# A change to a kernel

A Trainium2 kernel in raw Bass. Each change is traced through the code before it is run; then its result is given, and at the end why.

## The inputs

From the reference program:

~~~python
kernel_name = 'mk_conv_preact_d2_conv_nchw512_r2_c85ee6'
~~~

The reference program's inputs, by name, type and shape:

~~~text
x: float32 [16, 256, 32, 32]
L0_conv_negative_dict: float32 [256, 256]
L1_conv_norm_g: float32 [256]
L1_conv_norm_b: float32 [256]
L1_conv_in_proj_w: float32 [256, 64]
L1_conv_conv_w: float32 [128, 4]
L1_conv_conv_b: float32 [128]
L1_conv_x_proj_w: float32 [36, 128]
L1_conv_dt_proj_w: float32 [128, 4]
L1_conv_dt_proj_b: float32 [128]
L1_conv_A_log: float32 [128, 16]
L1_conv_D_param: float32 [128]
L1_conv_out_proj_w: float32 [64, 128]
L1_conv_proj_w: float32 [256, 256]
L1_conv_proj_b: float32 [256]
L1_conv_skip_scale: float32 [1]
~~~

## The kernel

This version passes the check below. Parts that the changes do not touch are left out, as marked.

~~~python
from contextlib import ExitStack
import concourse.bass as bass
from concourse import mybir
ALU = mybir.AluOpType
ACT = mybir.ActivationFunctionType
F32 = mybir.dt.float32
BF16 = mybir.dt.bfloat16
U32 = mybir.dt.uint32
P = 128
NB = 16
CH = 256
NJ = CH // P
L = 1024
HALF = 512
NC = 4
DM = CH // NC
NS = 16
NU = 16
RING = 4
# ... lines 20 to 22 left out
WORDS = 256
PAD = 3
# ... lines 25 to 80 stand in the diff
            continue
        names.append(name)
    return names
# ... lines 84 to 90 stand in the diff
        return [(SINGLE[name], (name, 0))]
    if name.startswith("a_sim") or name == "a_norm1":
        return []
    if name.startswith("c_proj"):
        return [(int(name[-1]), (name, 0))]
    return [(0 if "mean" in name else 1, (name, 0))]
SETUP_USES = [(0, "dtw"), (1, "pb")] + [(i % 2, ("word", i)) for i in range(4)]
STATS = ["mean0", "square0", "mean1", "square1"]
# ... lines 99 to 105 stand in the diff
    def __init__(self):
        self.at, self.count = {}, {}
        self.note("pro", SETUP_USES + [u for n in A_ALL for u in bank_use(n, 0)]
                  + [u for n in PREP_ALL for u in bank_use(n, NC - 1)])
# ... lines 110 to 116 stand in the diff
            self.at[kind, key] = (bank, n[bank])
            n[bank] += 1
        self.count[kind] = n
    def __call__(self, kind, b, key):
        bank, place = self.at[kind, key]
        before = 0
        if kind != "pro":
            before = self.count["pro"][bank]
        if kind in (LOOP, LAST, "tail"):
# ... lines 126 to 128 left out
        if kind in (LAST, "tail"):
            before += self.count[LOOP][bank] * (NB - 2)
# ... lines 131 to 141 stand in the diff
        def sb(name, shape, dt=F32):
            return ctx.enter_context(nc.sbuf_tensor(name, shape, dt))
        def ps(name, shape):
            return ctx.enter_context(nc.psum_tensor(name, shape, F32))
        def sem(name):
            return ctx.enter_context(nc.semaphore(name))
        ub = ps("ub", [P, 2, L])
        yp = ps("yp", [P, 2, HALF])
        mb = ps("mb", [P, 2, HALF])
# ... lines 151 to 153 left out
        xc = sb("xc", [P, 2, L])
        zz = sb("zz", [P, 2, L])
        b_all = sb("b_all", [P, 2, L])
        c_all = sb("c_all", [P, 2, L])
        state = sb("state", [P, RING, L])
        xs = sb("xs", [P, NC, L + PAD + 1])
        e_x = sb("e_x", [P, L])
        e_z = sb("e_z", [P, L])
# ... lines 162 to 167 stand in the diff
        xt = sb("xt", [P, NJ, L])
        gt = sb("gt", [P, NJ, L])
# ... lines 170 to 186 left out
        col = sb("col", [P, N_COLS])
        a_neg = sb("a_neg", [P, NS])
# ... lines 189 to 201 stand in the diff
        idb = sb("idb", [P, P], BF16)
        oneb = sb("oneb", [P, P], BF16)
# ... lines 204 to 217 left out
        taps_f = ym[:, 0, P:3 * P].rearrange("p (k d) -> p k d", k=2)
        s_w = sem("weights_in")
        s_x = sem("x_in")
        s_xs = [sem(f"xs_in{c}") for c in range(NC)]
        s_x2st = sem("x2_stored")
        s_x2ld = sem("x2_back")
        s_out = sem("out_stored")
        m_full = [sem(f"shared_full{i}") for i in range(2)]
        m_free = [sem(f"shared_free{i}") for i in range(2)]
# ... lines 227 to 229 left out
        bx_done = sem("bx_multiplied")
        decayed = sem("decay_ready")
        scanned = sem("scanned")
        gated = sem("state_times_c")
        summed = sem("y_summed")
        y_taken = sem("y_gated")
# ... lines 236 to 247 left out
        dt_one = sem("dt_exp_plus_one")
# ... lines 249 to 255 stand in the diff
        p_newton = [sem(f"pool_newton{g}") for g in range(2)]
# ... lines 257 to 282 left out
        def hold_here(eng):
            eng.sem_inc(passed, 1)
        block = ctx.enter_context(nc.Block())
        @block.sync
        def _(sp):
            def await_(sem_, value):
                if not isinstance(value, int) or value > 0:
# ... lines 290 to 297 stand in the diff
            for dst, src in loads:
                sp.dma_start(dst, src).then_inc(s_w, 16)
            def load_chunk(c, t, kind, b):
                await_(xn_done, NJ * t + c // 2 + 1)
                after = (c + 1) % NC
                if kind != "pro" and not (kind == FIRST and after == 0):
                    for q in range(2):
                        bank, use = banks(kind, b, (f"post_out{q}", after))
                        await_(m_free[bank], use)
                src = xn[DM * (c % 2):DM * (c % 2) + DM, c // 2, :]
                sp.dma_start(xs[0:DM, c, PAD:PAD + L], src).then_inc(s_xs[c], 16)
                sp.dma_start(xs[DM:P, c, PAD + 1:PAD + 1 + L], src).then_inc(s_xs[c], 16)
            def store_x2(t):
                await_(x2_done, NJ * (t + 1))
                sp.dma_start(x2_v[t], xt[:]).then_inc(s_x2st, 16)
            def store_dt(m, par):
                await_(dt_copied, 2 * m + 2)
# ... lines 315 to 320 stand in the diff
                await_(scanned, n - RING + 1)
                if g == 0:
                    await_(s_dtst, 48 * (4 * b + c + 1))
                src = dt_s[c % 2, 8 * g:8 * g + 8, :].partition_broadcast(NS)
                dst = dtb[:, k, :]
                sp.dma_start(dst, src).then_inc(s_dtb[k], 16)
            def do(name, kind, b, c=0):
                t = b + 1
                if name == "x2_back":
                    await_(s_x2st, 16 * b)
                    sp.dma_start(res[:], x2_v[b - 1]).then_inc(s_x2ld, 16)
                elif name == "out":
                    for q in range(2):
                        bank, use = banks(kind, b, (f"c_proj1{q}", 0))
                        await_(m_free[bank], use)
# ... lines 336 to 341 stand in the diff
                    await_(a_sqd[1], NJ * t)
                    await_(s_x2st, 16 * t)
                    sp.dma_start(xt[:], x_v[t]).then_inc(s_x, 16)
# ... lines 345 to 350 left out
            def turn(kind, b):
                for c in range(NC):
                    for g in range(NU):
# ... lines 354 to 356 left out
                        ahead_c, ahead_g = divmod(NU * c + g + RING, NU)
                        if ahead_c < NC:
                            load_unit(b, ahead_c, ahead_g)
                        elif kind != LAST:
                            load_unit(b + 1, 0, ahead_g)
            store_x2(0)
# ... lines 363 to 368 stand in the diff
            turn(FIRST, 0)
            with sp.Fori(1, NB - 1) as b:
# ... lines 371 to 374 left out
            do("out_wait", "tail", NB)
        @block.gpsimd
        def _(pool):
            def chain(sem_, before):
                n = [0]
                def link(ins):
                    n[0] += 1
                    ins.then_inc(sem_, 1)
                    pool.wait_ge(sem_, before + n[0])
                    hold_here(pool)
                return link
            def do(name, kind, b, c):
                m = 4 * b + c + 1
                par = (c + 1) % 2
# ... lines 389 to 454 left out
                else:
                    h = int(name[-1])
                    tile, own, s_rs, done, t = ((gt, "a", al_rs, al_n, b + 1) if name[0] == "a"
# ... lines 458 to 460 left out
                    pool.wait_ge(m_free[bank], use)
                    for j in range(NJ):
                        v = tile[:, j, h * HALF:(h + 1) * HALF]
                        last = pool.tensor_tensor(v, v, rs[:, h, :], ALU.mult)
                    last.then_inc(done, 1)
# ... lines 466 to 472 stand in the diff
            def turn(kind, b):
                for c in range(NC):
# ... lines 475 to 480 left out
            pool.memset(xs[:, :, 0:PAD + 1], 0.0).then_inc(su_mem, 1)
# ... lines 482 to 493 left out
        def _(act):
            def rsqrt(dst, tmp, src, eps, ln_done, ln_count, done):
                act.activation(tmp, src, ACT.Ln, bias=eps).then_inc(ln_done, 1)
                act.wait_ge(ln_done, ln_count)
                return act.activation(dst, tmp, ACT.Exp, scale=-0.5).then_inc(done, 1)
            def sigmoid(e, clamped, ln_done, done, m):
# ... lines 500 to 502 left out
                act.activation(e, e, ACT.Exp, scale=-1.0).then_inc(done, 1)
            def do(name, kind, b, c):
                m = 4 * b + c + 1
                par = (c + 1) % 2
                t = b + 1
# ... lines 508 to 514 stand in the diff
                    act.activation(xc[:, par, cut], mb[:, bank, :], ACT.Identity,
                                   bias=col[:, C_CONVB + h:C_CONVB + h + 1]).then_inc(m_free[bank], 1)
                elif name.startswith("prep_z"):
                    at_least(act, y_taken, m - 1)
                    bank, use = banks(kind, b, (name, c))
                    act.wait_ge(m_full[bank], use)
                    act.activation(e_z[:, cut], mb[:, bank, :], ACT.Exp, scale=-1.0).then_inc(z_pre, 1)
                    act.activation(zz[:, par, cut], mb[:, bank, :], ACT.Copy).then_inc(m_free[bank], 1)
# ... lines 523 to 526 left out
                elif name.startswith("prep_raw"):
                    bank, use = banks(kind, b, (name, c))
                    act.wait_ge(m_full[bank], use)
                    act.activation(e_x[:, cut], mb[:, bank, :], ACT.Abs, bias=col[:, C_DTB + h:C_DTB + h + 1]).then_inc(dt_abs, 1)
                    act.activation(rl[:, cut], mb[:, bank, :], ACT.Relu,
                                   bias=col[:, C_DTB + h:C_DTB + h + 1]).then_inc(m_free[bank], 1)
                elif name in ("prep_dt0", "prep_dt1"):
                    at_least(act, s_dtst, 48 * m)
# ... lines 535 to 556 stand in the diff
                elif name == "prep_dt_one":
# ... lines 558 to 625 left out
            def turn(kind, b):
                for c in range(NC):
                    for g in range(NU):
                        ahead_c, ahead_g = divmod(NU * c + g + 1, NU)
# ... lines 630 to 633 left out
                        for j in (2 * g, 2 * g + 1):
# ... lines 635 to 641 stand in the diff
            last.then_inc(su_act, 1)
# ... lines 643 to 647 left out
            for name in ("a_gs00", "a_gs01", "a_rstd0", "a_affine00", "a_affine01", "a_rn", "a_oht0", "a_oht1",
# ... lines 649 to 656 stand in the diff
            with act.Fori(1, NB - 1) as b:
# ... lines 658 to 662 left out
        def _(dve):
            def chain(sem_, before):
                n = [0]
                def link(ins):
                    n[0] += 1
                    ins.then_inc(sem_, 1)
                    dve.wait_ge(sem_, before + n[0])
                    hold_here(dve)
                return link
            def do(name, kind, b, c):
                m = 4 * b + c + 1
# ... lines 674 to 694 stand in the diff
                        scalar=col[lo:lo + DM, C_SKIP:C_SKIP + 1], in1=mb[lo:lo + DM, bank, :],
                        op0=ALU.mult, op1=ALU.add).then_inc(m_free[bank], 1)
                elif name.startswith("prep_u"):
                    h = int(name[-1])
                    cut = slice(h * HALF, (h + 1) * HALF)
                    bank, use = banks(kind, b, (f"prep_dt{h}", c))
                    dve.wait_ge(dt_copied, 2 * m + h + 1)
                    dve.tensor_tensor(u[:, par, cut], mb[:, bank, :], xc[:, par, cut], ALU.mult).then_inc(m_free[bank], 1)
                elif name.startswith("a_stat"):
# ... lines 704 to 708 left out
                    link = chain(v_stat[g], 4 * t + 2 * j)
# ... lines 710 to 755 left out
                elif name.startswith("c_out"):
                    h, mm = int(name[-2]), int(name[-1])
                    cut = slice(h * HALF, (h + 1) * HALF)
# ... lines 759 to 773 left out
                elif name[2:5] == "ctr":
                    h = int(name[-1])
                    src, dst, own, s_sq, tt = ((gt, gt, "a", al_sq, t) if name[0] == "a"
                                               else (ym, cd, "c", cl_sq, b - 1))
                    bank0, use0 = banks(kind, b, (f"{own}_mean{h}", 0))
                    dve.wait_ge(m_full[bank0], use0)
# ... lines 780 to 783 left out
                    last.then_inc(m_free[bank0], 1)
# ... lines 785 to 791 stand in the diff
            def scan(b, c, g):
                n = 64 * b + 16 * c + g
# ... lines 794 to 800 stand in the diff
                for c in range(NC):
# ... lines 802 to 808 left out
            link = chain(su_dve, 0)
# ... lines 810 to 816 stand in the diff
                    here, there = slice(a * TURN, (a + 1) * TURN), slice((1 - a) * TURN, (2 - a) * TURN)
                    dve.tensor_tensor(wtap[:, 1, k, here], w_in_f[:, there], taps_f[:, k, there], ALU.mult)
            dve.tensor_scalar(ncb[:], col[:, C_CONVB:C_CONVB + 2], -1.0, None, ALU.mult)
            link(dve.tensor_copy(word_hml[:, 0, :, :], word_f))
            dve.sem_inc(su_pe_ready, 1)
# ... lines 822 to 831 left out
            dve.sem_inc(su_words, 1)
            dve.wait_ge(m_full[0], 1)
            link(dve.tensor_copy(wdt[:].rearrange("p h d -> p (h d)"), mb[:, 0, 0:2 * P]))
            dve.sem_inc(m_free[0], 1)
            dve.wait_ge(m_full[1], 1)
# ... lines 837 to 843 stand in the diff
                bank, use = banks("pro", -1, ("word", i))
                dve.wait_ge(m_full[bank], use)
                link(dve.tensor_copy(wordn_t[:, j, k * P:(k + 1) * P], mb[:, bank, 0:P]))
                dve.sem_inc(m_free[bank], 1)
            dve.sem_inc(su_done, 1)
# ... lines 849 to 861 left out
        def _(pe):
            def enter(kind, b, key):
                bank, use = banks(kind, b, key)
                at_least(pe, m_free[bank], use - 1)
                return bank
            def do(name, kind, b, c):
                m = 4 * b + c + 1
                cm = (c + 1) % NC
                bm = b + 1 if c == NC - 1 else b
                par = (c + 1) % 2
                t = b + 1
                h = int(name[-1]) if name[-1] in "01" else 0
                cut = slice(h * HALF, (h + 1) * HALF)
                if name.startswith("prep_xc"):
                    pe.wait_ge(s_xs[cm], 32 * (bm + 1))
                    bank = enter(kind, b, (name, c))
                    for k in range(2):
                        first = PAD - 2 * k + h * HALF
# ... lines 880 to 910 stand in the diff
                    pe.matmul(mb[:, bank, 0:2 * NJ], grp[:], gs[:].rearrange("p a j -> p (a j)"),
                              start=True, stop=True).then_inc(m_full[bank], 1)
# ... lines 913 to 933 left out
                elif name.startswith("a_turn"):
# ... lines 935 to 937 left out
                    dst = mb[:, bank, :].bitcast(BF16).rearrange("p (k t) -> p k t", k=2)
# ... lines 939 to 951 left out
                elif name.startswith("a_word"):
# ... lines 953 to 958 left out
                    last.then_inc(m_full[bank], 1)
                elif name.startswith("c_proj"):
                    h, mm = int(name[-2]), int(name[-1])
# ... lines 962 to 968 stand in the diff
                    if name[0] == "a":
# ... lines 970 to 974 left out
                    bank = enter(kind, b, (name, 0))
                    for j in range(NJ):
# ... lines 977 to 986 stand in the diff
                    last = pe.matmul(ub[:, g % 2, h * HALF:(h + 1) * HALF], spr[lo:lo + 32, g % 4, :],
                                     u[lo:lo + 32, c % 2, h * HALF:(h + 1) * HALF], start=True, stop=True)
                last.then_inc(ub_full, 1)
            def sum_states(b, c, g):
# ... lines 991 to 1008 stand in the diff
                            spread_u(b + 1, 0, 0)
                        for name in plan(PE_SEQ, PE_BATCH, kind, c, 2 * g):
# ... lines 1011 to 1015 left out
                        elif kind != FIRST:
# ... lines 1017 to 1030 stand in the diff
            for i in range(4):
                k, j = divmod(i, 2)
                bank = enter("pro", -1, ("word", i))
                pe.transpose(mb[:, bank, 0:P], word_q[:, k, j * P:(j + 1) * P], idf[:]).then_inc(m_full[bank], 1)
            pe.wait_ge(su_done, 1)
            for name in A_ALL:
# ... lines 1037 to 1042 stand in the diff
                turn(LOOP, b)
# ... lines 1044 to 1050 stand in the diff
    import numpy as np
    import concourse.bacc as _bacc
    from concourse.bass_utils import run_bass_kernel_spmd as _run
    g = {k.replace("L1_conv_", ""): np.asarray(v) for k, v in inputs.items()}
    def both(a):
        return np.stack([a, np.roll(a, TURN, axis=0)], axis=1)
    x_proj = g["x_proj_w"]
    cols = np.concatenate([
# ... lines 1059 to 1065 stand in the diff
    for k in range(2):
        w_taps[:DM, k] = taps[3 - 2 * k]
# ... lines 1068 to 1075 left out
            spread[p, v] = place + 8 * v == p % 32
# ... lines 1077 to 1086 stand in the diff
        "group_mean": np.kron(np.eye(P // 8, dtype=np.float32), np.full((8, 8), 0.125, np.float32)),
        "spread": spread, "gather": gather,
# ... lines 1089 to 1091 left out
    for name, a in arrays.items():
        a = np.ascontiguousarray(a)
        named[f"in_{name}"] = a
        args.append(nc.dram_tensor(f"in_{name}", a.shape, mybir.dt.from_np(a.dtype), kind="ExternalInput").ap())
# ... lines 1096 to 1099 left out
~~~

## The check

Each version is built for the chip and then run in the instruction-level simulator with its race detector on. The run must end, and the outputs must be finite and agree with the reference within bounds. A version can fail by a data race, a semaphore race, a deadlock, NaN or inf, wrong values, a read of memory that it has not written, or a refusal by the build. The simulator fills memory that was never written with NaN and refuses most reads of bytes that still belong to an earlier tile. The race detector takes semaphore waits and drains, with what follows from them, as order. Queue order serves between TensorE's matmuls and transposes, except in the row-tile case below; on another engine it does not order a compute instruction's write after an earlier compute instruction's read, whatever the distance. It also counts as data races, when nothing orders them, two engines on one PSUM bank and 32-partition quadrant, reads included; two matmuls from different row tiles of one tiling mode into one bank and quadrant; and two Pool instructions in which different Q7 cores both read or both write the same 16 partitions, the cores being counted from each operand's start partition. A wait on an engine's compute instruction covers its earlier compute instructions. Most reads of SBUF or PSUM bytes last written under another tensor's name are refused, padding included.

## Change 1, to the kernel above

~~~diff
--- before.py
+++ after.py
@@ -25,56 +25,55 @@
 LN_EPS = 1e-5
 GN_EPS = 1e-5
 E_MAX = float(2.0 ** 60)
-C_CONVB, C_DTB, C_ALOG, C_G, C_B, C_PB, C_SKIP, N_COLS = 0, 2, 4, 20, 22, 24, 26, 27
+C_CONVB, C_DTB, C_ALOG, C_G, C_B, C_PB, C_SKIP, C_GT, N_COLS = 0, 2, 4, 20, 22, 24, 26, 27, 29
 TURN = 64
 def at_least(eng, sem, value):
     if isinstance(value, int) and value <= 0:
         return
     eng.wait_ge(sem, value)
-PE_SEQ = {4: ["prep_xc0"], 5: ["prep_xc1"], 7: ["post_out0"], 8: ["post_out1"], 12: ["prep_raw0"], 13: ["prep_raw1"],
-          18: ["prep_dt0"], 19: ["prep_dt1"], 20: ["prep_b0"], 21: ["prep_b1"], 22: ["prep_c0"], 23: ["prep_c1"],
-          24: ["prep_z0"], 25: ["prep_z1"]}
-ACT_SEQ = {5: ["prep_xc0"], 6: ["prep_xc1"], 8: ["prep_sig_x"], 13: ["prep_raw0"], 14: ["prep_raw1"],
-           15: ["prep_dt_exp", "prep_dt_one"], 16: ["prep_dt_ln"], 19: ["prep_dt0"], 20: ["prep_dt1"],
-           21: ["prep_b0"], 22: ["prep_b1"], 23: ["prep_c0"], 24: ["prep_c1"], 25: ["prep_z0"], 26: ["prep_z1"],
-           27: ["prep_ready"], 30: ["prep_sig_z"]}
-DVE_SEQ = {4: ["post_gate"], 8: ["post_skip0"], 9: ["post_skip1"], 20: ["prep_u0"], 21: ["prep_u1"]}
-POOL_SEQ = {6: ["prep_clamp_x"], 10: ["prep_silu_x"], 16: ["prep_dd"], 28: ["prep_clamp_z"], 31: ["prep_silu_z"]}
-SP_SEQ = {22: ["prep_store"]}
-PE_BATCH = {(0, 9): ["a_group0"], (0, 26): ["a_norm0", "a_norm1", "a_sim00", "a_sim01"], (0, 28): ["a_sim10", "a_sim11"],
-            (0, 29): ["a_sim20", "a_sim21"], (0, 30): ["a_sim30", "a_sim31"],
-            (1, 0): ["c_mean0", "c_square0"], (1, 3): ["c_mean1", "c_square1"], (1, 9): ["c_proj00"], (1, 10): ["c_proj01"],
-            (1, 11): ["a_turn0", "a_turn1"], (1, 14): ["a_keep0", "a_word00"], (1, 15): ["a_word01", "a_keep1"],
-            (1, 16): ["a_word10", "a_word11"], (1, 26): ["c_proj10"], (1, 27): ["c_proj11"], (1, 28): ["a_group1"],
-            (2, 10): ["a_mean0", "a_square0"], (2, 14): ["a_mean1", "a_square1"]}
-ACT_BATCH = {(0, 4): ["a_gs00"], (0, 6): ["a_gs01"], (0, 12): ["a_rstd0"], (0, 17): ["a_affine00"], (0, 18): ["a_affine01"],
-             (0, 27): ["a_rn"], (0, 28): ["c_sq0"], (0, 29): ["c_sq1"],
-             (1, 1): ["c_msq0"], (1, 3): ["c_rs0", "c_msq1"], (1, 5): ["c_rs1"],
-             (1, 11): ["a_oht0"], (1, 12): ["a_oht1"], (1, 25): ["a_gs10"], (1, 27): ["a_gs11"], (2, 0): ["a_rstd1"],
-             (2, 4): ["a_affine10"], (2, 7): ["a_affine11"], (2, 11): ["a_msq0"], (2, 13): ["a_rs0"], (2, 15): ["a_msq1"],
-             (2, 17): ["a_rs1"], (2, 24): ["a_xn0"], (2, 25): ["a_xn1"]}
-DVE_BATCH = {(0, 3): ["a_stat00"], (0, 5): ["a_stat01"], (0, 10): ["a_gm0"],
+PE_SEQ = {3: ["post_d"], 5: ["prep_xc0"], 6: ["prep_xc1"], 14: ["prep_raw0"], 15: ["prep_raw1"], 16: ["prep_bc"],
+          19: ["prep_part0"], 20: ["prep_dt0"], 21: ["prep_part1"], 22: ["prep_dt1"], 24: ["prep_z"]}
+ACT_SEQ = {6: ["prep_xc0"], 7: ["prep_xc1"], 9: ["prep_sig_x"], 15: ["prep_raw0"], 16: ["prep_raw1"],
+           17: ["prep_dt_exp", "prep_dt_one"], 18: ["prep_dt_ln", "prep_bc0", "prep_bc1"], 21: ["prep_dt0"], 23: ["prep_dt1"],
+           25: ["prep_z0"], 26: ["prep_z1"], 28: ["prep_sig_z"]}
+DVE_SEQ = {4: ["post_gate"], 22: ["prep_u0"], 24: ["prep_u1"]}
+POOL_SEQ = {8: ["prep_clamp_x"], 10: ["prep_silu_x"], 18: ["prep_dd"], 28: ["prep_clamp_z"], 31: ["prep_silu_z"]}
+SP_SEQ = {20: ["prep_bc_store"], 23: ["prep_bc_load"], 24: ["prep_store"]}
+PE_BATCH = {(0, 8): ["post_out"], (0, 10): ["a_group0"], (0, 26): ["a_norm0", "a_norm1"], (0, 27): ["a_sim00", "a_sim01"],
+            (0, 28): ["a_sim10", "a_sim11"], (0, 29): ["a_sim20", "a_sim21"], (0, 30): ["a_sim30", "a_sim31"],
+            (1, 0): ["c_mean0"], (1, 1): ["c_square0"], (1, 7): ["c_mean1"], (1, 8): ["c_square1"],
+            (1, 9): ["a_turn0", "a_turn1"], (1, 10): ["post_out"], (1, 11): ["a_keep0", "a_word00"],
+            (1, 12): ["a_word01", "a_keep1"], (1, 13): ["a_word10", "a_word11"], (1, 23): ["a_group1"],
+            (1, 25): ["c_proj00"], (1, 26): ["c_proj01"], (1, 28): ["c_proj10"], (1, 29): ["c_proj11"],
+            (2, 0): ["a_mean0"], (2, 1): ["a_square0"], (2, 8): ["post_out"], (2, 11): ["a_mean1"], (2, 12): ["a_square1"],
+            (3, 8): ["post_out"]}
+ACT_BATCH = {(0, 6): ["a_gs00"], (0, 8): ["a_gs01"], (0, 13): ["a_rstd0"], (0, 19): ["a_affine00"], (0, 20): ["a_affine01"],
+             (0, 27): ["a_rn"], (0, 29): ["c_sq0"], (0, 30): ["c_sq1"],
+             (1, 2): ["c_msq0"], (1, 4): ["c_rs0"], (1, 8): ["c_msq1"], (1, 10): ["a_oht0", "a_oht1"], (1, 11): ["c_rs1"],
+             (1, 20): ["a_gs10"], (1, 21): ["a_gs11"], (1, 27): ["a_rstd1"], (1, 30): ["a_affine10"], (1, 31): ["a_affine11"],
+             (2, 2): ["a_msq0"], (2, 4): ["a_rs0"], (2, 13): ["a_msq1"], (2, 14): ["a_rs1"], (2, 19): ["a_xn0"], (2, 20): ["a_xn1"]}
+DVE_BATCH = {(0, 5): ["a_stat00"], (0, 7): ["a_stat01"], (0, 9): ["post_skip0"], (0, 10): ["post_skip1"], (0, 11): ["a_gm0"],
              (0, 28): ["a_pick0", "a_idx0"], (0, 29): ["a_pick1", "a_idx1"], (0, 30): ["a_pick2", "a_idx2"],
-             (0, 31): ["a_pick3", "a_idx3"], (1, 2): ["c_var0", "c_ctr0"], (1, 4): ["c_var1", "c_ctr1"],
-             (1, 10): ["c_out00"], (1, 11): ["c_out01"], (1, 15): ["a_keep0", "a_mix00"], (1, 16): ["a_mix01", "a_keep1"],
-             (1, 17): ["a_mix10", "a_mix11"], (1, 24): ["a_stat10"], (1, 26): ["a_stat11"], (1, 27): ["c_out10"],
-             (1, 28): ["c_out11"], (1, 29): ["a_gm1"], (2, 12): ["a_var0", "a_ctr0"], (2, 16): ["a_var1", "a_ctr1"]}
-POOL_BATCH = {(0, 10): ["a_mom0"], (0, 12): ["a_newton0"], (0, 20): ["a_squares"], (0, 22): ["a_xg0"], (0, 24): ["a_xg1"],
-              (0, 30): ["a_hot0", "a_hot1"], (1, 0): ["a_hot2", "a_hot3"], (1, 4): ["c_scale0"], (1, 8): ["c_scale1"],
-              (1, 20): ["a_x20"], (1, 22): ["a_x21"], (1, 30): ["a_mom1"], (2, 2): ["a_newton1"],
-              (2, 14): ["a_scale0"], (2, 18): ["a_scale1"]}
-SP_BATCH = {(0, 0): ["x_in", "x2_back"], (0, 12): ["xs3"], (1, 28): ["x2_store"], (1, 30): ["out"], (2, 10): ["out_wait"],
-            (2, 27): ["xs0", "xs1"], (3, 12): ["xs2"]}
+             (0, 31): ["a_pick3", "a_idx3"], (1, 3): ["c_var0", "c_ctr0"], (1, 9): ["c_var1", "c_ctr1"],
+             (1, 11): ["post_skip0", "post_skip1"], (1, 12): ["a_keep0", "a_mix00"], (1, 13): ["a_mix01", "a_keep1"],
+             (1, 14): ["a_mix10", "a_mix11"], (1, 19): ["a_stat10"], (1, 20): ["a_stat11"], (1, 25): ["a_gm1"],
+             (1, 26): ["c_out00"], (1, 27): ["c_out01"], (1, 29): ["c_out10"], (1, 30): ["c_out11"],
+             (2, 3): ["a_var0", "a_ctr0"], (2, 9): ["post_skip0"], (2, 10): ["post_skip1"], (2, 13): ["a_var1", "a_ctr1"],
+             (3, 9): ["post_skip0"], (3, 10): ["post_skip1"]}
+POOL_BATCH = {(0, 12): ["a_mom0"], (0, 14): ["a_newton0"], (0, 22): ["a_squares"], (0, 24): ["a_xg0"], (0, 26): ["a_xg1"],
+              (0, 30): ["a_hot0", "a_hot1"], (1, 0): ["a_hot2", "a_hot3"], (1, 4): ["c_scale0"], (1, 12): ["c_scale1"],
+              (1, 16): ["a_x20"], (1, 17): ["a_x21"], (1, 26): ["a_mom1"], (1, 28): ["a_newton1"],
+              (2, 4): ["a_scale0"], (2, 16): ["a_scale1"]}
+SP_BATCH = {(0, 0): ["x_in", "x2_back"], (0, 12): ["xs3"], (1, 21): ["x2_store"], (1, 31): ["out"], (2, 10): ["out_wait"],
+            (2, 22): ["xs0", "xs1"], (3, 12): ["xs2"]}
 FIRST, LOOP, LAST = "first", "loop", "last"
 def plan(seq_plan, batch_plan, kind, c, j):
     names = []
-    for name in seq_plan.get(j, []):
+    for name in seq_plan.get(j, []) + batch_plan.get((c, j), []):
         if name.startswith("post") and kind == FIRST and c == 0:
             continue
         if name.startswith("prep") and kind == LAST and c == NC - 1:
             continue
-        names.append(name)
-    for name in batch_plan.get((c, j), []):
         if kind == FIRST and (name in ("x2_back", "out", "out_wait") or name.startswith("c_")):
             continue
         if kind == LAST and (name.startswith("a_") or name in ("x_in", "x2_store", "xs0", "xs1", "xs2")):
@@ -84,7 +83,14 @@
 SINGLE = {"a_group0": 0, "a_norm0": 0, "a_sim00": 1, "a_sim10": 0, "a_sim20": 1, "a_sim30": 0,
           "a_turn0": 0, "a_turn1": 1, "a_keep0": 0, "a_word00": 1, "a_word01": 0, "a_keep1": 1,
           "a_word10": 0, "a_word11": 1, "a_group1": 0}
+PAIRED = ("prep_bc", "prep_z", "post_out")
 def bank_use(name, c):
+    if name in PAIRED:
+        return [(h, (f"{name}{h}", c)) for h in range(2)]
+    if name.startswith("prep_dt") or name == "post_d":
+        return []
+    if name.startswith("prep_part"):
+        return [(int(name[-1]), (f"prep_dt{name[-1]}", c))]
     if name.startswith(("prep", "post")):
         return [(int(name[-1]), (name, c))]
     if name in SINGLE:
@@ -99,7 +105,8 @@
 A_ALL = (["a_group0", "a_norm0", "a_norm1"] + [f"a_sim{i}{k}" for i in range(4) for k in range(2)]
          + ["a_turn0", "a_turn1", "a_keep0", "a_word00", "a_word01", "a_keep1", "a_word10", "a_word11", "a_group1"]
          + ["a_" + w for w in STATS])
-PREP_ALL = [f"prep_{w}{h}" for w in ("xc", "raw", "dt", "b", "c", "z") for h in range(2)]
+PREP_ALL = ["prep_xc0", "prep_xc1", "prep_raw0", "prep_raw1", "prep_bc", "prep_part0", "prep_dt0", "prep_part1", "prep_dt1",
+            "prep_z"]
 C_STATS = ["c_" + w for w in STATS]
 C_PROJ = [f"c_proj{h}{m}" for h in range(2) for m in range(NJ)]
 class Banks:
@@ -110,7 +117,7 @@
         for kind in (FIRST, LOOP, LAST):
             self.note(kind, [u for c in range(NC) for j in range(SEQ_STEPS)
                              for n in plan(PE_SEQ, PE_BATCH, kind, c, j) for u in bank_use(n, c)])
-        self.note("tail", [u for n in ["post_out0", "post_out1"] + C_STATS + C_PROJ for u in bank_use(n, 0)])
+        self.note("tail", [u for n in ["post_out"] + C_STATS + C_PROJ for u in bank_use(n, 0)])
     def note(self, kind, uses):
         n = [0, 0]
         for bank, key in uses:
@@ -131,11 +138,12 @@
         if kind == "tail":
             before += self.count[LAST][bank]
         return bank, before + place + 1
-def build(nc, x, words, cols, w_in, w_z, w_taps, w_b, w_c, w_dt, w_xdt, w_out, w_proj,
+def build(nc, x, words, cols, w_in, w_z, w_taps, w_bc, w_dt, w_xdt, w_out, w_proj,
           iota, ident_f, ident_b, ident_neg, diag_d, group_mean, spread, gather, out):
     x_v = x.rearrange("b (j p) h w -> b p j (h w)", p=P)
     out_v = out.rearrange("b (j p) h w -> b p j (h w)", p=P)
     x2_v = nc.dram_tensor("x2_scratch", (NB, P, NJ, L), F32).ap()
+    bc_s = nc.dram_tensor("bc_scratch", (2, 2 * NS, L), F32).ap()
     dt_s = nc.dram_tensor("dt_scratch", (2, P, L), F32).ap()
     banks = Banks()
     with ExitStack() as ctx:
@@ -162,6 +170,7 @@
         rl = sb("rl", [P, L])
         ll = sb("ll", [P, L])
         yy = sb("yy", [P, L])
+        bcs = sb("bcs", [DM, HALF])
         ym = sb("ym", [P, NJ, L])
         cd = sb("cd", [P, NJ, L])
         res = sb("res", [P, NJ, L])
@@ -189,13 +198,12 @@
         ncb = sb("ncb", [P, 2])
         pb2 = sb("pb2", [P, NJ])
         wtap = sb("wtap", [P, 2, 2, P])
-        wz = sb("wz", [DM, 2, P])
-        wb = sb("wb", [P, 2, P])
-        wc = sb("wc", [P, 2, P])
+        wz = sb("wz", [P, P])
+        wbc = sb("wbc", [P, 2, 2 * NS])
         wdt4 = sb("wdt4", [4, 2, 2, P])
         wdt = sb("wdt", [P, 2, P])
         wo = sb("wo", [P, 2, DM])
-        wp = sb("wp", [P, NJ, CH])
+        wp = sb("wp", [P, 2, NJ, CH])
         idf = sb("idf", [P, P])
         nidf = sb("nidf", [P, P])
         dd = sb("dd", [P, 2, P])
@@ -249,7 +257,10 @@
         dt_less = sem("dt_exp_rounded")
         dt_ln = sem("dt_ln")
         dt_copied = sem("dt_copied")
-        seq_ready = sem("sequence_ready")
+        bc_copied = sem("bc_copied")
+        s_bcst = sem("bc_stored")
+        s_ball = sem("b_broadcast")
+        s_call = sem("c_broadcast")
         v_stat = [sem(f"dve_stat{g}") for g in range(2)]
         a_gsd = [sem(f"moments_ready{g}") for g in range(2)]
         p_mom = [sem(f"pool_moments{g}") for g in range(2)]
@@ -290,8 +301,8 @@
                     sp.wait_ge(sem_, value)
                     hold_here(sp)
             loads = [(col[:], cols), (word_f, words.rearrange("(k p) c -> p k c", p=P)), (w_in_f, w_in),
-                     (taps_f, w_taps), (wz[:], w_z), (wb[:], w_b), (wc[:], w_c), (wdt4[:, 0, :, :], w_dt), (wdt4[:, 1, :, :], w_xdt),
-                     (wo[:], w_out), (wp[:], w_proj.rearrange("(j p) o -> p j o", p=P)), (idf[:], ident_f),
+                     (taps_f, w_taps), (wz[:], w_z), (wbc[:], w_bc), (wdt4[:, 0, :, :], w_dt), (wdt4[:, 1, :, :], w_xdt),
+                     (wo[:], w_out), (wp[:], w_proj), (idf[:], ident_f),
                      (idb[:], ident_b), (nidf[:], ident_neg), (dd[:], diag_d), (grp[:], group_mean), (spr[:], spread),
                      (gat[:], gather), (iot[:], iota)]
             sp.dma_start(xt[:], x_v[0]).then_inc(s_x, 16)
@@ -315,6 +326,18 @@
                 sp.dma_start(dt_s[par, :, 0:HALF], dt[:, 0:HALF]).then_inc(s_dtst, 16)
                 sp.dma_start(dt_s[par, TURN:P, HALF:L], dt[0:TURN, HALF:L]).then_inc(s_dtst, 16)
                 sp.dma_start(dt_s[par, 0:TURN, HALF:L], dt[TURN:P, HALF:L]).then_inc(s_dtst, 16)
+            def store_bc(m, par):
+                await_(bc_copied, 2 * m + 2)
+                for h in range(2):
+                    sp.dma_start(bc_s[par, :, h * HALF:(h + 1) * HALF],
+                                 bcs[32 * h:32 * h + 32, :]).then_inc(s_bcst, 16)
+            def load_bc(m, par):
+                await_(s_bcst, 32 * (m + 1))
+                await_(bx_done, 16 * (m - 1))
+                await_(gated, 16 * (m - 1))
+                for dst, first, done in ((b_all, 0, s_ball), (c_all, NS, s_call)):
+                    src = bc_s[par, first:first + NS, :].unsqueeze(1).broadcast_to((NS, 8, L))
+                    sp.dma_start(dst[:, par, :], src).then_inc(done, 16)
             def load_unit(b, c, g):
                 k = g % RING
                 n = 64 * b + 16 * c + g
@@ -336,6 +359,10 @@
                     sp.dma_start(out_v[b - 1], res[:]).then_inc(s_out, 16)
                 elif name == "out_wait":
                     await_(s_out, 16 * b)
+                elif name == "prep_bc_store":
+                    store_bc(4 * b + c + 1, (c + 1) % 2)
+                elif name == "prep_bc_load":
+                    load_bc(4 * b + c + 1, (c + 1) % 2)
                 elif name == "prep_store":
                     store_dt(4 * b + c + 1, (c + 1) % 2)
                 elif name == "x_in":
@@ -363,6 +390,8 @@
             await_(su_mem, 1)
             for c in range(3):
                 load_chunk(c, 0, "pro", -1)
+            store_bc(0, 0)
+            load_bc(0, 0)
             store_dt(0, 0)
             for g in range(RING):
                 load_unit(0, 0, g)
@@ -466,7 +495,7 @@
             def gate(b, c, g):
                 n = 64 * b + 16 * c + g
                 if g == 0:
-                    pool.wait_ge(seq_ready, 4 * b + c + 1)
+                    pool.wait_ge(s_call, 16 * (4 * b + c + 1))
                 pool.wait_ge(scanned, n + 1)
                 v = state[:, g % RING, :]
                 pool.tensor_tensor(v, v, c_all[:, c % 2, :], ALU.mult).then_inc(gated, 1)
@@ -508,7 +537,7 @@
                 h = int(name[-1]) if name[-1] in "01" else 0
                 cut = slice(h * HALF, (h + 1) * HALF)
                 if name.startswith("prep_xc"):
-                    at_least(act, summed, 16 * (m - 2) + 1)
+                    at_least(act, y_taken, m - 1)
                     bank, use = banks(kind, b, (name, c))
                     act.wait_ge(m_full[bank], use)
                     act.activation(e_x[:, cut], mb[:, bank, :], ACT.Exp, bias=ncb[:, h:h + 1], scale=-1.0).then_inc(x_pre, 1)
@@ -535,22 +564,13 @@
                     bank, use = banks(kind, b, (name, c))
                     act.wait_ge(m_full[bank], use)
                     act.activation(dt[:, cut], mb[:, bank, :], ACT.Copy).then_inc(dt_copied, 1)
-                elif name in ("prep_b0", "prep_b1"):
-                    at_least(act, bx_done, 16 * (m - 1))
+                elif name in ("prep_bc0", "prep_bc1"):
+                    at_least(act, s_bcst, 32 * m)
                     bank, use = banks(kind, b, (name, c))
                     act.wait_ge(m_full[bank], use)
-                    act.activation(b_all[:, par, cut], mb[:, bank, :], ACT.Copy).then_inc(m_free[bank], 1)
-                elif name in ("prep_c0", "prep_c1"):
-                    at_least(act, gated, 16 * (m - 1))
-                    bank, use = banks(kind, b, (name, c))
-                    act.wait_ge(m_full[bank], use)
-                    act.activation(c_all[:, par, cut], mb[:, bank, :], ACT.Copy).then_inc(m_free[bank], 1)
-                elif name == "prep_ready":
-                    for q in range(2):
-                        bank, use = banks(kind, b, (f"prep_c{q}", c))
-                        act.wait_ge(m_free[bank], use)
-                        hold_here(act)
-                    act.sem_inc(seq_ready, 1)
+                    act.activation(bcs[32 * h:32 * h + 32, :], mb[32 * h:32 * h + 32, bank, :], ACT.Copy).then_inc(bc_copied, 1)
+                    act.wait_ge(bc_copied, 2 * m + h + 1)
+                    act.sem_inc(m_free[bank], 1)
                 elif name == "prep_dt_exp":
                     act.wait_ge(dt_abs, 2 * (m + 1))
                     act.activation(e_x[:], e_x[:], ACT.Exp, scale=-1.0).then_inc(dt_exp, 1)
@@ -635,7 +655,7 @@
                             for name in plan(ACT_SEQ, ACT_BATCH, kind, c, j):
                                 do(name, kind, b, c)
             act.preload_act_table_set("natural_log_exp_and_others")
-            act.wait_ge(s_w, 16 * 19)
+            act.wait_ge(s_w, 16 * 18)
             act.activation(a_neg[:], col[:, C_ALOG:C_ALOG + NS], ACT.Exp)
             for k in range(2):
                 last = act.activation(word_n[:, k, :], word_f[:, k, :], ACT.Square, accum_out=wn[:, 0, k:k + 1])
@@ -649,8 +669,7 @@
                          "a_gs10", "a_gs11", "a_rstd1", "a_affine10", "a_affine11", "a_msq0", "a_rs0", "a_msq1", "a_rs1", "a_xn0", "a_xn1"):
                 do(name, "pro", -1, 0)
             for name in ("prep_xc0", "prep_xc1", "prep_sig_x", "prep_raw0", "prep_raw1", "prep_dt_exp", "prep_dt_one",
-                         "prep_dt_ln", "prep_dt0", "prep_dt1", "prep_b0", "prep_b1", "prep_c0", "prep_c1", "prep_z0",
-                         "prep_z1", "prep_ready", "prep_sig_z"):
+                         "prep_dt_ln", "prep_bc0", "prep_bc1", "prep_dt0", "prep_dt1", "prep_z0", "prep_z1", "prep_sig_z"):
                 do(name, "pro", -1, NC - 1)
             decay(0, 0, 0)
             turn(FIRST, 0)
@@ -674,21 +693,21 @@
                 par = (c + 1) % 2
                 t = b + 1
                 if name == "post_gate":
-                    dve.wait_ge(summed, 16 * (m - 1))
+                    dve.wait_ge(summed, 17 * (m - 1))
                     dve.wait_ge(z_silu, m - 1)
                     dve.tensor_tensor(yy[:], yp[:].rearrange("p h l -> p (h l)"), zz[:, par, :],
                                       ALU.mult).then_inc(y_taken, 1)
                 elif name.startswith("post_skip"):
                     h = int(name[-1])
                     q = (c - 1) % NC
-                    lo = DM * (q % 2)
+                    lo = DM * ((q + h) % 2)
                     bank, use = banks(kind, b, (f"post_out{h}", c))
                     dve.wait_ge(m_full[bank], use)
                     if c == 1:
                         if kind != FIRST:
                             mean_bank, mean_use = banks(kind, b, ("c_mean1", 0))
                             dve.wait_ge(m_free[mean_bank], mean_use)
-                    start = PAD + q % 2 + h * HALF
+                    start = PAD + (q + h) % 2 + h * HALF
                     dve.scalar_tensor_tensor(
                         out=ym[lo:lo + DM, q // 2, h * HALF:(h + 1) * HALF],
                         in0=xs[lo:lo + DM, q, start:start + HALF],
@@ -785,7 +804,7 @@
             def multiply(b, c, g):
                 n = 64 * b + 16 * c + g
                 if g == 0:
-                    dve.wait_ge(seq_ready, 4 * b + c + 1)
+                    dve.wait_ge(s_ball, 16 * (4 * b + c + 1))
                 dve.wait_ge(ub_full, n + 1)
                 v = ub[:, g % 2, :]
                 dve.tensor_tensor(v, v, b_all[:, c % 2, :], ALU.mult).then_inc(bx_done, 1)
@@ -794,7 +813,7 @@
                 k = g % RING
                 dve.wait_ge(bx_done, n + 1)
                 dve.wait_ge(decayed, n + 1)
-                at_least(dve, summed, n - RING + 1)
+                at_least(dve, summed, n - RING + 1 + (4 * b + c if g >= RING else 4 * b + c - 1))
                 dve.tensor_tensor_scan(state[:, k, :], dtb[:, k, :], ub[:, g % 2, :], 0.0,
                                        ALU.mult, ALU.add).then_inc(scanned, 1)
             def turn(kind, b):
@@ -810,7 +829,7 @@
             dve.memset(oneb[:], 1.0)
             dve.memset(onef[:], 1.0)
             dve.memset(mean_w[:], 1.0 / CH)
-            dve.wait_ge(s_w, 16 * 19)
+            dve.wait_ge(s_w, 16 * 18)
             for k in range(2):
                 dve.tensor_tensor(wtap[:, 0, k, :], w_in_f, taps_f[:, k, :], ALU.mult)
                 for a in range(2):
@@ -837,7 +856,8 @@
             link(dve.tensor_tensor(pb2[:], mb[:, 1, 0:NJ], col[:, C_PB:C_PB + NJ], ALU.add))
             dve.sem_inc(m_free[1], 1)
             for j in range(NJ):
-                link(dve.tensor_scalar(wp[:, j, :], wp[:, j, :], col[:, C_G + j:C_G + j + 1], None, ALU.mult))
+                for h, first in ((0, C_G), (1, C_GT)):
+                    link(dve.tensor_scalar(wp[:, h, j, :], wp[:, h, j, :], col[:, first + j:first + j + 1], None, ALU.mult))
             link(dve.tensor_scalar(a_neg[:], a_neg[:], -1.0, None, ALU.mult))
             for i in range(4):
                 k, j = divmod(i, 2)
@@ -880,31 +900,44 @@
                         last = pe.matmul(mb[:, bank, :], wtap[:, h, k, :], xs[:, cm, first:first + HALF],
                                          start=(k == 0), stop=(k == 1))
                     last.then_inc(m_full[bank], 1)
-                elif name.startswith("prep_z"):
-                    bank = enter(kind, b, (name, c))
-                    pe.matmul(mb[:, bank, :], wz[:, h, :], xs[0:DM, cm, PAD + h * HALF:PAD + (h + 1) * HALF],
-                              start=True, stop=True).then_inc(m_full[bank], 1)
+                elif name == "prep_z":
+                    for q in range(2):
+                        bank = enter(kind, b, (f"prep_z{q}", c))
+                        lo = DM * q
+                        first = PAD + q + q * HALF
+                        pe.matmul(mb[:, bank, :], wz[lo:lo + DM, :], xs[lo:lo + DM, cm, first:first + HALF],
+                                  start=True, stop=True).then_inc(m_full[bank], 1)
                 elif name.startswith("prep_raw"):
                     pe.wait_ge(x_silu, m + 1)
                     bank = enter(kind, b, (name, c))
                     pe.matmul(mb[:, bank, :], wdt[:, h, :], xc[:, par, cut], start=True, stop=True).then_inc(m_full[bank], 1)
-                elif name.startswith("prep_dt"):
+                elif name == "prep_bc":
+                    for q in range(2):
+                        bank = enter(kind, b, (f"prep_bc{q}", c))
+                        pe.matmul(mb[32 * q:32 * q + 32, bank, :], wbc[:, q, :], xc[:, par, q * HALF:(q + 1) * HALF],
+                                  start=True, stop=True).then_inc(m_full[bank], 1)
+                elif name.startswith("prep_part"):
                     pe.wait_ge(dt_ln, m + 1)
-                    pe.wait_ge(dt_less, m + 1)
-                    bank = enter(kind, b, (name, c))
+                    bank = enter(kind, b, (f"prep_dt{h}", c))
                     pe.matmul(mb[:, bank, :], idf[:], rl[:, cut], start=True, stop=False)
                     pe.matmul(mb[:, bank, :], idf[:], ll[:, cut], start=False, stop=False)
+                elif name.startswith("prep_dt"):
+                    pe.wait_ge(dt_less, m + 1)
+                    bank = banks(kind, b, (name, c))[0]
                     pe.matmul(mb[:, bank, :], idf[:], e_x[:, cut], start=False, stop=False)
                     pe.matmul(mb[:, bank, :], nidf[:], e_z[:, cut], start=False, stop=True).then_inc(m_full[bank], 1)
-                elif name in ("prep_b0", "prep_b1", "prep_c0", "prep_c1"):
-                    bank = enter(kind, b, (name, c))
-                    w = wb if name[5] == "b" else wc
-                    pe.matmul(mb[:, bank, :], w[:, h, :], xc[:, par, cut], start=True, stop=True).then_inc(m_full[bank], 1)
+                elif name == "post_d":
+                    for q in range(2):
+                        last = pe.matmul(yp[:, q, :], dd[:, q, :], xc[:, (c - 1) % 2, q * HALF:(q + 1) * HALF],
+                                         start=False, stop=True)
+                    last.then_inc(summed, 1)
                 elif name.startswith("post_out"):
                     pe.wait_ge(y_taken, m - 1)
-                    lo = DM * ((c - 1) % 2)
-                    bank = enter(kind, b, (name, c))
-                    pe.matmul(mb[lo:lo + DM, bank, :], wo[:, h, :], yy[:, cut], start=True, stop=True).then_inc(m_full[bank], 1)
+                    for q in range(2):
+                        lo = DM * ((c - 1 + q) % 2)
+                        bank = enter(kind, b, (f"post_out{q}", c))
+                        pe.matmul(mb[lo:lo + DM, bank, :], wo[:, q, :], yy[:, q * HALF:(q + 1) * HALF],
+                                  start=True, stop=True).then_inc(m_full[bank], 1)
                 elif name.startswith("a_group"):
                     pe.wait_ge(a_gsd[h], NJ * (t + 1))
                     bank = enter(kind, b, (name, 0))
@@ -962,7 +995,7 @@
                     pe.wait_ge(cl_n, 2 * (b - 1) + h + 1)
                     bank = enter(kind, b, (name, 0))
                     for j in range(NJ):
-                        last = pe.matmul(mb[:, bank, :], wp[:, j, mm * P:(mm + 1) * P],
+                        last = pe.matmul(mb[:, bank, :], wp[:, h, j, mm * P:(mm + 1) * P],
                                          cd[:, j, h * HALF:(h + 1) * HALF], start=(j == 0), stop=(j == NJ - 1))
                     last.then_inc(m_full[bank], 1)
                 else:
@@ -977,10 +1010,12 @@
                         last = pe.matmul(mb[:, bank, :], mean_w[:], tile[:, j, cut], start=(j == 0),
                                          stop=(j == NJ - 1))
                     last.then_inc(m_full[bank], 1)
+            def sequence_ready(kind, b, c):
+                for q in range(2):
+                    bank, use = banks(kind, b, (f"prep_dt{q}", c))
+                    pe.wait_ge(m_free[bank], use)
             def spread_u(b, c, g):
                 n = 64 * b + 16 * c + g
-                if g == 0:
-                    pe.wait_ge(seq_ready, 4 * b + c + 1)
                 at_least(pe, scanned, n - 1)
                 for h in range(2):
                     lo = (32 * (g // 4) + h * TURN) % P
@@ -991,18 +1026,18 @@
                 n = 64 * b + 16 * c + g
                 if g == 0:
                     at_least(pe, y_taken, 4 * b + c)
-                    for h in range(2):
-                        pe.matmul(yp[:, h, :], dd[:, h, :], xc[:, c % 2, h * HALF:(h + 1) * HALF], start=True, stop=False)
                 pe.wait_ge(gated, n + 1)
                 for h in range(2):
                     lo = (32 * (g // 4) + h * TURN) % P
                     last = pe.matmul(yp[lo:lo + 32, h, :], gat[:, 24 - 8 * (g % 4):56 - 8 * (g % 4)],
-                                     state[:, g % RING, h * HALF:(h + 1) * HALF], start=False, stop=(g % 4 == 3))
+                                     state[:, g % RING, h * HALF:(h + 1) * HALF], start=(g % 4 == 0), stop=False)
                 last.then_inc(summed, 1)
             def turn(kind, b):
                 for c in range(NC):
                     for g in range(NU):
                         ahead_c, ahead_g = divmod(NU * c + g + 1, NU)
+                        if ahead_g == 0 and not (kind == LAST and c == NC - 1):
+                            sequence_ready(kind, b, c)
                         if ahead_c < NC:
                             spread_u(b, ahead_c, ahead_g)
                         elif kind != LAST:
@@ -1017,14 +1052,14 @@
                             sum_states(b - 1, NC - 1, NU + g - LAG)
                         for name in plan(PE_SEQ, PE_BATCH, kind, c, 2 * g + 1):
                             do(name, kind, b, c)
-            pe.wait_ge(s_w, 16 * 19)
+            pe.wait_ge(s_w, 16 * 18)
             pe.wait_ge(su_pe_ready, 1)
             for h in range(2):
                 last = pe.matmul(mb[:, 0, h * P:(h + 1) * P], wdt4[:, 1, h, :], wdt4[:, 0, h, :], start=True, stop=True)
             last.then_inc(m_full[0], 1)
             for mm in range(NJ):
                 for j in range(NJ):
-                    last = pe.matmul(mb[:, 1, mm:mm + 1], wp[:, j, mm * P:(mm + 1) * P], col[:, C_B + j:C_B + j + 1],
+                    last = pe.matmul(mb[:, 1, mm:mm + 1], wp[:, 0, j, mm * P:(mm + 1) * P], col[:, C_B + j:C_B + j + 1],
                                      start=(j == 0), stop=(j == NJ - 1))
             last.then_inc(m_full[1], 1)
             pe.wait_ge(su_words, 1)
@@ -1037,6 +1072,7 @@
                 do(name, "pro", -1, 0)
             for name in PREP_ALL:
                 do(name, "pro", -1, NC - 1)
+            sequence_ready("pro", -1, NC - 1)
             spread_u(0, 0, 0)
             turn(FIRST, 0)
             with pe.Fori(1, NB - 1) as b:
@@ -1044,7 +1080,7 @@
             turn(LAST, NB - 1)
             for g in range(NU - LAG, NU):
                 sum_states(NB - 1, NC - 1, g)
-            for name in ["post_out0", "post_out1"] + C_STATS + C_PROJ:
+            for name in ["post_d", "post_out"] + C_STATS + C_PROJ:
                 do(name, "tail", NB, 0)
 def kernel(**inputs):
     import ml_dtypes
@@ -1059,7 +1095,8 @@
         both(g["conv_b"]), both(g["dt_proj_b"]),
         g["A_log"].reshape(NU, 8, NS).transpose(2, 1, 0).reshape(P, NU),
         g["norm_g"].reshape(NJ, P).T, g["norm_b"].reshape(NJ, P).T, g["proj_b"].reshape(NJ, P).T,
-        np.broadcast_to(g["skip_scale"].reshape(1, 1), (P, 1))], axis=1)
+        np.broadcast_to(g["skip_scale"].reshape(1, 1), (P, 1)),
+        np.roll(g["norm_g"].reshape(NJ, P).T, TURN, axis=0)], axis=1)
     w_in_t = g["in_proj_w"][:P].T
     taps = g["conv_w"].T
     w_taps = np.empty((P, 2, P), taps.dtype)
@@ -1077,10 +1114,10 @@
     diag_d[np.arange(P), :, np.arange(P)] = both(g["D_param"].reshape(P))
     arrays = {
         "x": g["x"], "words": g["L0_conv_negative_dict"], "cols": cols,
-        "w_in": np.concatenate([w_in_t, w_in_t], axis=0), "w_z": both(g["in_proj_w"][P:]).transpose(2, 1, 0), "w_taps": w_taps,
-        "w_b": both(np.repeat(x_proj[4:4 + NS], 8, axis=0).T), "w_c": both(np.repeat(x_proj[4 + NS:], 8, axis=0).T),
+        "w_in": np.concatenate([w_in_t, w_in_t], axis=0), "w_z": both(g["in_proj_w"][P:]).transpose(1, 2, 0).reshape(P, P), "w_taps": w_taps,
+        "w_bc": both(x_proj[4:].T),
         "w_dt": both(g["dt_proj_w"]).transpose(2, 1, 0), "w_xdt": both(x_proj[:4].T).transpose(2, 1, 0),
-        "w_out": both(g["out_proj_w"].T), "w_proj": g["proj_w"].T,
+        "w_out": both(g["out_proj_w"].T), "w_proj": both(g["proj_w"].T.reshape(NJ, P, CH).transpose(1, 0, 2)),
         "iota": np.broadcast_to(np.arange(WORDS, dtype=np.float32), (P, WORDS)),
         "ident_f": np.eye(P, dtype=np.float32), "ident_b": np.eye(P, dtype=ml_dtypes.bfloat16),
         "ident_neg": -np.eye(P, dtype=np.float32), "diag_d": diag_d,
~~~

### Trace

1. Hunks in order.
- Plan tables: new steps for all five engines; `plan` merges its two loops. `C_GT` at columns 27-28, `N_COLS` 29.
- `bank_use`, `PREP_ALL`, tail list: paired names, `prep_part`, `post_d`.
- `build`: `w_bc`, DRAM `bc_s`, SBUF `bcs`; `wz`, `wbc`, `wp` reshaped.
- Semaphores `bc_copied`, `s_bcst`, `s_ball`, `s_call`; `seq_ready` goes.
- SP: `store_bc`, `load_bc`. Pool `gate`, DVE `multiply` wait on the loads.
- ACT: `prep_xc` waits on `y_taken`; `prep_bc` copies to `bcs`.
- DVE: counts of 17 per chunk, `post_skip` partitions, `wp` scaling.
- PE: split z, bc, part/dt, `post_d`, `post_out`, `sequence_ready`, gather start flags.
- Host arrays.

2. Loads and shapes. The list holds col, words, w_in, taps, wz, wbc, two wdt4, wo, wp, idf, idb, nidf, dd, grp, spr, gat, iot: 18, matching `16 * 18`. `both(in_proj_w[P:])` is (128,2,64); `transpose(1, 2, 0).reshape(P, P)` puts half h in rows 64h. `wp` source is (128,2,2,256). `w_bc` is (128,2,32). Columns sum to 27+2=29. Argument order agrees with `build`. SBUF growth is near 1.8 KiB (wz -512, wb and wc -2048, wbc +256, wp +2048, bcs +2048 bytes); the total cannot be formed.

3. Do the halves of `ym` still mean the right channels? `post_out` writes `lo = DM * ((c - 1 + q) % 2)`; `post_skip` reads `lo = DM * ((q + h) % 2)` with q=c-1, the same parity. For c=1: h=0 rows 0-63, start PAD; h=1 rows 64-127, start PAD+1+512, and those rows were loaded at `PAD + 1`. Half 1 of `ym` is thus rotated by 64 within each 128 rows. `w_proj` is rolled on the partition axis for h=1, scaled by the rolled `C_GT`, and read as `wp[:, h, j, ...]`. Means over channels ignore the order. `pb2` uses `wp[:, 0, ...]` with unrotated `C_B`, and DVE waits `m_full[1]` before scaling. Consistent.

4. Split z. q=1 reads rows 64-127 from PAD+1+512 to 1028 = L+PAD+1, inside `xs`. The two K=64 row tiles write banks 0 and 1, never one bank, and `enter` waits for the previous reader of each. The row-tile hazard does not arise.

5. `yp` accumulation. The dd matmul was the opener; now gathers open: `start=(g % 4 == 0)`. Unit g writes quadrant (g//4 + 2h) mod 4 of bank h. g=0,4,8,12 each open a new quadrant, so no opener clears another's bits: the Trainium skill's PSUM page gives clearing per bank and written quadrant. By g=15 all four quadrants and all 512 columns hold bits, so `post_d` with `start=False` adds everywhere.

6. Does `post_d` stand after all 16 gathers? It is at j=3, step 1, after that step's `sum_states(b - 1, NC - 1, NU + g - LAG)` form. LAG is in a line left out. With LAG=2, step 0 sums unit 14, step 1 unit 15, then `post_d`; step 2 sums unit 0, which waits `y_taken`. The printed lines do not contradict this, but the value is unseen.

7. Counts of `summed`. `post_gate` waits `17 * (m - 1)`: 16 gathers plus one `post_d` per chunk. Tail: m=65, 17*64=1088=1024+64. Scan, chunk 1: g=0, n=16 gives 13+0, the thirteenth gather, unit 12, correct. g=4, n=20 gives 17+1=18: 16 gathers, `post_d`, unit 16. Correct. Chunk 0, g=3: 0-1, skipped; g=4: 1+0, unit 0. Middle trip b=2,c=1,g=4: n=148, 145+9=154: 144 gathers, nine `post_d`, one gather. These close.

8. Is `xc` overwritten before `post_d` reads it? `prep_xc` of chunk m writes parity of m-2; `post_d` for m-2 ran in the current c. ACT waits `y_taken` >= m-1, whose gate waited 17*(m-1). Ordered. DVE gate is at j=4, ACT at j=6, so nothing circles.

9. B and C path. PE writes `mb[32q:32q+32, bank q]`; ACT waits `m_full`, copies, waits `bc_copied` 2m+h+1 (m=0: 1, 2), then raises `m_free`. The key ("prep_bc0", c) exists through `PAIRED`. Rewriting `bcs` waits `s_bcst` 32*m, all earlier stores landed. The load waits 32*(m+1). Both halves of `bc_s[par]` are written before any read. Rows 0-15 are B, 16-31 C; the broadcast (16,8,L) maps row n to partitions 8n..8n+7, which is the old `np.repeat` layout; `load_unit` uses the same kind of split.

10. WAR on `bc_s[par]`: `store_bc(m)` has no direct wait on the loads of m-2. Through `bc_copied`, ACT had waited `y_taken` m-1, hence `summed`, `gated` and `scanned` of chunk m-2, hence Pool's `s_call` and DVE's `s_ball` for m-2. Ordered. WAR on `b_all`/`c_all`: `bx_done` and `gated` at 16*(m-1) cover chunks up to m-2.

11. Can `s_ball` 16*(m+1) be met by a mixture of loads m and m+1? `load_bc(m+1)` issues at j=23 of turn m. SP has by then passed `await_(scanned, n - RING + 1)` for about unit 14 of chunk m, thus unit 10 was scanned, thus `s_ball` was met. Scan of unit 4 needed `summed` of unit 0, so `s_call` was met too. No mixture.

12. Removed `seq_ready`. PE's need was `u`: `sequence_ready` waits both `prep_dt` frees, which `prep_u` raises. The prologue calls it before `spread_u(0, 0, 0)`. DVE and Pool needed `b_all` and `c_all`: replaced by load waits.

13. part/dt split: part0 opens bank 0 at j=19, dt0 at 20, nothing between uses bank 0; likewise part1 at 21, dt1 at 22 on bank 1. `rl` and `ll` precede `dt_ln` on ACT; `e_x` and `e_z` await `dt_less`.

14. Deadlock by bank order. c=1: `a_group1` takes bank 0 at 23 after `prep_u0` (DVE 22); `prep_z` at 24 waits `a_gm1` (DVE 25, step 12). DVE's step 12 needs at most ub unit 13, spread at the start of PE's step 12, and `summed` of unit 8, done at step 10. No circle. `post_out` (1,10) follows `a_oht` (ACT 10); `a_keep0` (1,11) waits `post_skip0` (DVE 11), same reasoning. ACT `prep_sig_z` 28 waits Pool's clamp at 28, with decay already issued ahead. SP's j=20 and 24 waits trail ACT 18 and 23, with units four ahead loaded. The order inside the DVE and Pool turns is partly left out.

15. `ym` rewrite by `post_skip` at c=1 (DVE 11) waits `c_mean1` free, raised by `c_ctr1` at DVE 9. `xs0`, `xs1` at (2,22) follow `a_xn` at 19 and 20; `xs2` at (3,12) follows the skips at 9 and 10.

16. Weighing: no fault was met in the printed lines. The riskiest new access is the `bc_s` store over an older load's source, closed by `at_least(act, y_taken, m - 1)` with the load waits behind it. Remaining doubt rests on LAG and the left-out turn bodies. A pass is forecast.

Verdict before the run: it passes the check (chance of passing: 77 in 100).

### Result

The version passed the check. It also gave the right result on a Trainium2 chip.

## Why change 1 passed

A near version read memory that it had not written, or went out of bounds:

~~~text
RuntimeError: Attempt to read data for sbuf tensor yy (id: 19) accessed memory that's uninitialized
~~~

From that version to this one:

~~~diff
--- before.py
+++ after.py
@@ -70,11 +70,9 @@
 def plan(seq_plan, batch_plan, kind, c, j):
     names = []
-    for name in seq_plan.get(j, []):
+    for name in seq_plan.get(j, []) + batch_plan.get((c, j), []):
         if name.startswith("post") and kind == FIRST and c == 0:
             continue
         if name.startswith("prep") and kind == LAST and c == NC - 1:
             continue
-        names.append(name)
-    for name in batch_plan.get((c, j), []):
         if kind == FIRST and (name in ("x2_back", "out", "out_wait") or name.startswith("c_")):
             continue
~~~

The change moves `post_out0` and `post_out1` from `PE_SEQ` into `PE_BATCH` as one `post_out` per chunk, for c = 0 at (0, 8), and `post_skip0` and `post_skip1` into `DVE_BATCH`. In the first turn, at c = 0, there is no earlier chunk to finish. `plan` must therefore drop every `post` name there, including those from the batch tables. The merged loop, `seq_plan.get(j, []) + batch_plan.get((c, j), [])`, applies `if name.startswith("post") and kind == FIRST and c == 0: continue` to both.

The near version applies that filter only to sequence names. `post_gate`, the writer of `yy` and still in `DVE_SEQ`, is dropped, while `post_out` at (0, 8) stays. There m = 1, so `pe.wait_ge(y_taken, m - 1)` waits for 0 and holds nothing back. The matmul then reads `yy[:, q * HALF:(q + 1) * HALF]`, which nothing has written. The message names uninitialized `yy`, which fits this read. In the kernel before the change the same two loops were safe, because all `post` names stood in the sequence tables. The deciding rule, that memory must be written before it is read, comes from the check and the message.

The `yp` regrouping also holds: each quadrant's opener precedes `post_d`, and 17 increments per chunk match the gate's wait.

The trace in hindsight. The forecast was right. Step 1 noted that `plan` merges its two loops, but no later step tested the filter against the names moved into the batch tables, so the place where the near version broke was not examined. Steps 5 and 7 closed the accumulation and counting risks with correct numbers: 17*64 = 1088, and 144 + 9 + 1 = 154. Step 6 rested on the unseen LAG, and step 14 on LAG and partly unseen turn bodies; the pass and the right chip result settle those doubts for this run. Step 16 ranked the `bc_s` store as riskiest, while the near version's run points to the first-turn filter.

To carry over. When scheduled work moves from one plan table to another, check that each skip rule for the first and last turns still covers the moved names, and that a wait for count 0 is not all that guards a first read.
